# A change to a kernel

A Trainium2 kernel in Tile. Each change is traced through the code before it is run; then its result is given, and at the end why.

## The inputs

From the reference program:

~~~python
kernel_name = 'mk_gps_d1_gnn_r8_cf39e1'
~~~

The reference program's inputs, by name, type and shape:

~~~text
x: float32 [12500, 256]
src: int32 [200000]
dst: int32 [200000]
edge_weight: float32 [200000]
L0_gnn_W: float32 [256, 256]
L0_gnn_b: float32 [256]
L0_mix_Wqkv: float32 [1536, 256]
L0_mix_Wout: float32 [256, 512]
L0_mix_bout: float32 [256]
L0_ffn_gate_w: float32 [256, 8]
L0_ffn_gate_b: float32 [8]
L0_ffn_w1: float32 [8, 256, 1024]
L0_ffn_b1: float32 [8, 1024]
L0_ffn_w2: float32 [8, 1024, 256]
L0_ffn_b2: float32 [8, 256]
~~~

## The kernel

This version passes the check below. Parts that the changes do not touch are left out, as marked.

~~~python
from contextlib import ExitStack
import concourse.bass as bass
import concourse.tile as tile
from concourse import mybir
from concourse.bass import ds
from concourse._compat import with_exitstack
F32 = mybir.dt.float32
F32R = mybir.dt.float32r
BF = mybir.dt.bfloat16
I32 = mybir.dt.int32
AF = mybir.ActivationFunctionType
OP = mybir.AluOpType
AX = mybir.AxisListType
PSUM = bass.MemoryType.PSUM
DRAM = bass.MemoryType.DRAM
Off = bass.IndirectOffsetOnAxis
N, D, NE = 12500, 256, 200000
H, DH = 8, 64
E, F, CAP = 8, 1024, 1954
EPS = 1e-5
B = 115
NB = -(-N // B)
NL = N - (NB - 1) * B
NP = NB * B
R = 128
NT = -(-N // R)
RL = N - (NT - 1) * R
NS = -(-NB // 4) * 4
EB = 125
EC = NE // EB
CT = 16
NCH = EC // CT
RC = 48
CH = (0, 16, 46, NCH)
TB = (0, 2, 6, 16)
LCAP = TB[-1] * 128
# ... lines 37 to 43 stand in the diff
RBR = NOJOB + JR
W = 4
WAVES = (6, 9, 13, 17, 22)
WEND = 10
HOT = 4096.0
BIG = 1.0e6
FMAX = 3.4028234663852886e38
MAGIC = 12582912.0
@with_exitstack
def gps_layer(ctx: ExitStack, tc: tile.TileContext, x, src, dst, ew, gW, gb, Wqkv, Wout, bout,
              gate_w, gate_b, w1, b1, w2, b2, out):
    nc = tc.nc
    V, S, G, T, SY = nc.vector, nc.scalar, nc.gpsimd, nc.tensor, nc.sync
    ctx.enter_context(tc.manual_schedule())
    cst = ctx.enter_context(tc.tile_pool(name="cst", bufs=1))
    dram = ctx.enter_context(tc.tile_pool(name="dram", bufs=1, space=DRAM))
    xn_d = dram.tile([NT * R, D], F32, name="xn_d")
    h_d = dram.tile([NP, D], F32, name="h_d")
    b1_d = dram.tile([E, 128, F // 128], F32, name="b1_d")
    b2_d = dram.tile([E, 2, D], F32, name="b2_d")
    xt_d = dram.tile([NT, 128, 4 * R], F32, name="xt_d")
    L_d = dram.tile([LRR // RC, 2 * RC], F32, name="L_d")
    rb_d = dram.tile([RBR, RW], F32, name="rb_d")
# ... lines 67 to 70 left out
    ident = cst.tile([128, 128], F32, name="ident")
    V.tensor_scalar(ident, dif, 0.0, None, op0=OP.is_equal)
    identb = cst.tile([128, 128], BF, name="identb")
    V.tensor_copy(identb, ident)
    lows = cst.tile([128, 128], BF, name="lows")
    V.tensor_scalar(lows, dif, 0.0, None, op0=OP.is_gt)
    V.scalar_tensor_tensor(lows, identb, HOT, lows, op0=OP.mult, op1=OP.add)
    lowi = cst.tile([128, 128], BF, name="lowi")
    V.tensor_scalar(lowi, dif, 0.0, None, op0=OP.is_ge)
# ... lines 80 to 84 left out
    V.tensor_copy(io4, iof[:, :, None].to_broadcast([128, 128, 4]))
    ut_i = cst.tile([128, CT, CT + 1], I32, name="ut_i")
    G.iota(ut_i, pattern=[[-1, CT], [1, CT + 1]], base=0, channel_multiplier=0)
    U = cst.tile([128, CT, CT + 1], BF, name="U")
    V.tensor_scalar(U, ut_i, 0.0, None, op0=OP.is_gt)
    brow = cst.tile([2, 2, D], F32, name="brow")
    for k, a in enumerate((gb, bout)):
        SY.dma_start(brow[:, k], bcast(a, 2, D))
    V.tensor_add(brow[:, 0], brow[:, 0], brow[:, 1])
    bhl = cst.tile([2, D], F32R, name="bhl")
    bh = cst.tile([2, D], F32R, name="bh")
    V.tensor_copy(bh, brow[:, 0])
    first = cst.tile([2, 1], F32, name="first")
    V.tensor_copy(first, ident[:2, :1])
    V.tensor_tensor(brow[:, 1], brow[:, 0], bh, op=OP.subtract)
    V.tensor_tensor(brow[:, 0], bh, brow[:, 1], op=OP.subtract)
    V.scalar_tensor_tensor(bhl, brow[:, 0], first, brow[:, 1], op0=OP.mult, op1=OP.add)
    ones2 = cst.tile([2, 128], F32R, name="ones2")
    V.tensor_copy(ones2, onesb[:2])
    epsc = cst.tile([128, 1], F32, name="epsc")
    V.memset(epsc, EPS)
    nhot = cst.tile([128, 1], F32, name="nhot")
    V.memset(nhot, -HOT)
# ... lines 108 to 113 stand in the diff
            for c in range(2):
                T.matmul(p, lhs(h, c), rhs(k, c), start=(first and i == 0 and c == 0), stop=(last and i == 2 and c == 1))
    Mw = cst.tile([128, 2, 2, D], F32R, name="Mw")
    ga = ctx.enter_context(tc.tile_pool(name="ga", bufs=2))
    zr = ga.tile([128, 512], F32, name="zr", bufs=1)
    G.memset(zr, 0.0)
    def zero_fill(v):
        v = v.rearrange("a b -> (a b)").rearrange("(p q) -> p q", p=128)
        per = v.shape[1]
        for q in range(0, per, 512):
            n = min(per, q + 512) - q
            SY.dma_start(v[:, q:q + n], zr[:, :n])
            yield
    WgT = cst.tile([128, 2, 2, D], F32R, name="WgT")
    ecst = ctx.enter_context(ExitStack())
    ep = ecst.enter_context(tc.tile_pool(name="ep", bufs=1))
    key = ep.tile([EB, EC], F32, name="key")
    sbh = ep.tile([EB, EC], BF, name="sbh")
    wv = ep.tile([EB, EC], F32, name="wv")
    SY.dma_start(wv, ew.rearrange("(p c) -> p c", p=EB))
    with tc.tile_pool(name="ep0", bufs=1) as ep0:
        si = ep0.tile([EB, EC], I32, name="si")
        di = ep0.tile([EB, EC], I32, name="di")
        SY.dma_start(si, src.rearrange("(p c) -> p c", p=EB))
        SY.dma_start(di, dst.rearrange("(p c) -> p c", p=EB))
# ... lines 139 to 141 left out
        V.tensor_scalar(sb, sf, 1.0 / B, -(B - 1) / (2 * B), op0=OP.mult, op1=OP.add)
        V.tensor_scalar(sb, sb, MAGIC, None, op0=OP.add)
        V.tensor_scalar(sb, sb, MAGIC, None, op0=OP.subtract)
        V.tensor_copy(sbh, sb)
        V.scalar_tensor_tensor(sf, sb, -float(B), sf, op0=OP.mult, op1=OP.add)
        V.tensor_copy(key, di)
        V.scalar_tensor_tensor(key, key, 128.0, sf, op0=OP.mult, op1=OP.add)
# ... lines 149 to 170 left out
    def sort_one(c):
# ... lines 172 to 174 left out
        V.tensor_tensor(d["O"], io4[:EB, None, :NS].to_broadcast([EB, 4, NS, 4]), wide(sbh[:, cs], NS),
                        op=OP.is_equal)
    def sort_hot(c):
        d = C[c]
        d["pf"] = sps.tile([NS, CT + 1], F32, name="pq")
        for t in range(CT):
            T.matmul(d["pf"], d["O"][:, t // 4, :, t % 4], U[:EB, t, :], start=(t == 0), stop=(t == CT - 1))
        d["oi"] = so.tile([NS, 1], I32, name="oi", bufs=6)
        of = so.tile([NS, 1], F32, name="of")
        V.tensor_scalar(of, cnt[:, 0:1], float(LCAP), 2.0, op0=OP.min, op1=OP.mult)
        V.tensor_add(d["oi"], of, lbase)
    def sort_sum(c):
        d = C[c]
        pf = d.pop("pf")
        d["cc"] = so.tile([NS, CT], BF, name="cc")
        S.activation(d["cc"], pf[:, :CT], AF.Copy)
# ... lines 191 to 194 left out
    def sort_count(c, g):
        d = C[c]
        pc = d["pc", g] = sps.tile([EB, 4, NS], F32, name="pc")
        T.matmul(pc, lows[:EB, :EB], d["O"][:, g].rearrange("p s t -> p t s"), start=True, stop=False)
        for t in range(4):
            T.matmul(pc[:, t, :], d["cc"][:, 4 * g + t:4 * g + t + 1].to_broadcast([NS, EB]),
                     identb[:NS, :NS], start=False, stop=(t == 3))
    def sort_mask(c, g):
# ... lines 203 to 205 left out
        S.activation(d["cb"][:, g].rearrange("p s t -> p t s"), d.pop(("pc", g)), AF.Relu, bias=nhot[:EB])
    def sort_fold(c):
        d = C[c]
        cb = d.pop("cb")
        d["f2"] = so.tile([EB, 4, NS // 2, 4], BF, name="f2")
        V.tensor_tensor(d["f2"], cb[:, :, :NS // 2], cb[:, :, NS // 2:], op=OP.add)
    def sort_rank(c):
        d = C[c]
        f2 = d.pop("f2")
# ... lines 215 to 220 left out
    def sort_hit(c):
        d = C[c]
        d["R"] = so.tile([EB, 4, RC, 4], BF, name="R")
        V.tensor_tensor(d["R"], io4[:EB, None, :RC].to_broadcast([EB, 4, RC, 4]), wide(d["rk"], RC), op=OP.is_equal)
        d["Rm"] = so.tile([EB, 4, 4, RC, 2], F32, name="Rm")
    def sort_value(c, k):
        d = C[c]
        cs = slice(c * CT, (c + 1) * CT)
        V.tensor_tensor(d["Rm"][:, :, :, :, k], d["R"].rearrange("p g r t -> p g t r"),
                        (key, wv)[k][:, cs].rearrange("p (g t) -> p g t", t=4)[:, :, :, None].to_broadcast([EB, 4, 4, RC]),
                        op=OP.mult)
    def sort_wide(c, u):
# ... lines 233 to 236 left out
        S.activation(d["Of"][:, us].rearrange("p g t s -> p g s t"), d["O"][:, us], AF.Copy)
    def sort_place(c, u):
# ... lines 239 to 241 left out
        for t in range(4 * u, 4 * u + 4):
            T.matmul(d["pm"], d["Of"][:, u, t % 4, :], d["Rm"][:, u, t % 4], start=(t == 0), stop=(t == CT - 1))
    def sort_take(c):
        d = C[c]
        d["ms"] = so.tile([NS, RC, 2], F32, name="ms", bufs=3)
        S.activation(d["ms"], d.pop("pm"), AF.Copy)
    def sort_store(c):
        d = C.pop(c)
# ... lines 250 to 261 left out
    def sort_gen():
        for i in range(NCH + 3):
            for s, st in enumerate(STEPS):
                for f, back, *a in st:
                    if 0 <= i - back < NCH:
                        f(i - back, *a)
                yield (i - 2 if s >= 2 else i - 3), COST[s]
    sg = sort_gen()
    with tc.tile_pool(name="zp", bufs=2) as zp:
        xg, mv, rs, xn = {}, {}, {}, {}
        def ln_load(g):
            nb = min(4, NT - g)
            xg[g] = zp.tile([R, 4, D], F32, name="xg", bufs=3)
            if g + nb < NT:
                SY.dma_start(xg[g][:, :nb], x[g * R:(g + nb) * R].rearrange("(b p) d -> p b d", p=R))
                return
            V.memset(xg[g][:, nb - 1], 0.0)
            if nb > 1:
                SY.dma_start(xg[g][:, :nb - 1], x[g * R:(NT - 1) * R].rearrange("(b p) d -> p b d", p=R))
            SY.dma_start(xg[g][:RL, nb - 1], x[(NT - 1) * R:])
        def ln_stats(g):
            nb = min(4, NT - g)
            st = zp.tile([R, 4, 6], F32, name="st")
            mv[g] = zp.tile([R, 4, 2], F32, name="mv")
            for b in range(nb):
                V.bn_stats(st[:, b], xg[g][:, b])
            for b in range(nb):
                V.bn_aggr(mv[g][:, b], st[:, b])
            rs[g] = zp.tile([R, 2, 4], F32, name="rs")
            S.activation(rs[g][:, 0, :nb], mv[g][:, :nb, 1], AF.Sqrt, bias=epsc[:R])
        def ln_norm(g):
            nb = min(4, NT - g)
            r = rs.pop(g)
            V.reciprocal(r[:, 0, :nb], r[:, 0, :nb])
            V.scalar_tensor_tensor(r[:, 1, :nb], mv.pop(g)[:, :nb, 0], -1.0, r[:, 0, :nb], op0=OP.mult, op1=OP.mult)
            xn = zp.tile([R, 4, D], F32, name="xn")
            for b in range(nb):
                S.activation(xn[:, b], xg[g][:, b], AF.Identity, bias=r[:, 1, b:b + 1], scale=r[:, 0, b:b + 1])
            xg.pop(g)
            SY.dma_start(xn_d[g * R:(g + nb) * R].rearrange("(b p) d -> p b d", p=R), xn[:, :nb])
        def ln_gen():
            ln_load(0)
            ln_load(4)
            for g in range(0, NT + 4, 4):
                if g < NT:
                    ln_stats(g)
                yield
                if 0 <= g - 4 < NT:
                    ln_norm(g - 4)
                if g + 8 < NT:
                    ln_load(g + 8)
                yield
        zg = ln_gen()
        next(zg)
        for a, v in ((wg, gW.rearrange("(a p) c -> p a c", p=128)), (wo, Wout.rearrange("(a p) c -> p a c", p=128)),
# ... lines 317 to 319 left out
            SY.dma_start(a, v)
        sdone0 = lns = 0
        for k, _ in sg:
# ... lines 323 to 325 left out
            while lns < 58 * sdone0 / (8 * CH[1]):
# ... lines 327 to 330 left out
    at = wcst.enter_context(tc.tile_pool(name="at", bufs=2, side="right"))
    aps = ctx.enter_context(tc.tile_pool(name="aps", bufs=1, space=PSUM))
    ml, gt, sel, acc, old = {}, {}, {}, {}, {}
    LEAD = 10
    now = dict(P=0.0, E=0.0, V=0.0, A=0.0)
    def spend(cost):
        for k, c in zip("EVA", cost):
            if c:
                now[k] = max(now[k], now["P"]) + c
    def fits(cost):
        return all(now[k] <= now["P"] + 1500 for k, c in zip("EVA", cost) if c)
# ... lines 342 to 353 left out
    def lists(k, q):
# ... lines 355 to 359 left out
        SY.dma_start(mt[:, :ng].rearrange("p a b c -> p a (b c)"), lv)
# ... lines 361 to 371 left out
    def fetch(k, i):
# ... lines 373 to 377 left out
        now["P"] = max(now["P"], now["E"] - 8000, now["V"] - 8000) + 1045
    def select(k, i):
# ... lines 380 to 382 left out
        V.tensor_scalar(sel[i], iof[:, :B], ml[k, "sl", q][:, j, t:t + 1], ml[k, "mt", q][:, j, t, 1:2],
                        op0=OP.is_equal, op1=OP.mult)
# ... lines 385 to 388 left out
    def load_old(k, p):
        if k and 2 * p < NB:
            old[p] = ga.tile([B, 2, D], F32, name="old")
            v, n = rows_of(h_d, p)
            SY.dma_start(old[p][:, :n], v)
    def keep(k, p):
        v, n = rows_of(h_d, p)
        e = ga.tile([B, 2, D], F32, name="new")
        a = acc.pop(p)
        if k:
            V.tensor_tensor(e[:, :n], a[:, :n], old.pop(p)[:, :n], op=OP.add)
            spend((0, 600, 0))
        else:
            S.activation(e[:, :n], a[:, :n], AF.Copy)
            spend((0, 0, 550))
        SY.dma_start(v, e[:, :n])
    def gather(k, beside):
# ... lines 406 to 414 left out
        for i in range(nt):
# ... lines 416 to 430 left out
            T.matmul(acc[p][:, t // tb], sel.pop(i), gt.pop(i), start=(t % tb == 0), stop=(t % tb == tb - 1))
# ... lines 432 to 437 left out
    def attn_gen():
        cent = wp.tile([128, 128], F32, name="cent")
        V.tensor_copy(cent, ident)
# ... lines 441 to 443 left out
        for a in range(8):
            p = aps.tile([128, 2, 128], F32, name="kvp")
            for c in range(2):
                T.matmul(p[:, c, :], wkv[:, a, c * 128:(c + 1) * 128], cent, start=True, stop=True)
            split(WkvT[:, 0, :, a * 128:(a + 1) * 128], WkvT[:, 1, :, a * 128:(a + 1) * 128], p)
            yield (440, 400, 400)
        for a in range(2):
            p = aps.tile([128, 2, 128], F32, name="kvp")
            for c in range(2):
                T.transpose(p[:, c, :], wg[:, a, c * 128:(c + 1) * 128], ident)
            split(WgT[:, 0, :, a * 128:(a + 1) * 128], WgT[:, 1, :, a * 128:(a + 1) * 128], p)
            yield (250, 400, 400)
        for a in range(4):
            p = aps.tile([128, 2, 128], F32, name="kvp")
            for c in range(2):
                T.transpose(p[:, c, :], wo[:, c, a * 128:(a + 1) * 128], ident)
            S.activation(WoT[:, a, :], p.rearrange("p a b -> p (a b)"), AF.Copy)
            yield (250, 0, 400)
        pb = aps.tile([128, 2, 128], F32, name="kvp")
        T.transpose(pb[:, 0, :64], b1r, ident[:64, :64])
        b1t = wp.tile([128, E, F // 128], F32, name="b1t")
        S.activation(b1t.rearrange("p a b -> p (a b)"), pb[:, 0, :64], AF.Copy)
        SY.dma_start(b1_d.rearrange("e p f -> p e f"), b1t)
        b2h = wp.tile([E, 2, D], F32R, name="b2h")
        split(b2h[:, 0], b2h[:, 1], b2r)
        SY.dma_start(b2_d, b2h.bitcast(F32))
        yield (150, 300, 500)
        dots = aps.tile([128, 4, 128], F32, name="dots")
        xa, xt, sq, kv, ss = {}, {}, {}, {}, {}
        def load(b):
            xa[b] = at.tile([R, D], F32, name="xa", bufs=4)
            SY.dma_start(xa[b], xn_d[b * R:(b + 1) * R])
        def turn(b):
            p = px[b] = aps.tile([128, 2, R], F32, name="kvp") if "x" not in px else px["x"].tile(
                [128, 2, R], F32, name="py" if b % 2 else "pl")
            a = xa.pop(b)
            for c in range(2):
                T.transpose(p[:, c, :], a[:, c * 128:(c + 1) * 128], ident)
            xt[b] = at.tile([128, 2, 2, R], F32R, name="axt", bufs=3)
            S.activation(xt[b][:, 0], p, AF.Copy)
# ... lines 484 to 490 stand in the diff
            p = (px["x"] if u and "x" in px else aps).tile([R, 512], F32, name="kvp")
            mul3(p, lambda h, c: xt[b][:, h, c, :], lambda h, c: WkvT[:, h, c, u * 512:(u + 1) * 512])
            S.activation(sq[b][:, u * 8:u * 8 + 8, :].rearrange("p a b -> p (a b)"), p, AF.Square)
            S.activation(kv[b][:, u], p, AF.Copy)
        def var(b):
            ss[b] = at.tile([R, 16], F32, name="ss")
            V.tensor_reduce(ss[b], sq.pop(b), axis=AX.X, op=OP.add)
            V.tensor_scalar(ss[b], ss[b], 1.0 / DH, EPS, op0=OP.mult, op1=OP.add)
            V.tensor_tensor(ss[b][:, :8], ss[b][:, :8], ss[b][:, 8:], op=OP.mult)
            S.activation(ss[b][:, :8], ss[b][:, :8], AF.Sqrt)
        def scale(b):
            s = ss.pop(b)
            V.reciprocal(s[:, :8], s[:, :8])
            v = kv[b][:, 1].rearrange("p (a b) -> p a b", a=8)
            V.tensor_tensor(v, v, s[:, :8, None].to_broadcast([R, 8, DH]), op=OP.mult)
        def dot(b, hh):
            for h in hh:
                hs = slice(h * 128, h * 128 + 128)
                T.matmul(dots[:, h, :], kv[b][:, 0, hs], kv[b][:, 1, hs], start=(b == 0 and h == 0),
                         stop=(b == NT - 1 and h == 3), skip_group_check=True)
        def is_tile(b):
            return 0 <= b < NT
        load(0)
        load(1)
        for i in range(NT + 3):
            if i + 2 < NT:
                load(i + 2)
            if is_tile(i):
# ... lines 519 to 525 stand in the diff
            if is_tile(i - 2):
                var(i - 2)
            if is_tile(i - 3):
# ... lines 529 to 535 stand in the diff
            if is_tile(i - 3):
                dot(i - 3, (2, 3))
            yield (440, 650, 0)
        db = at.tile([128, 4, 128], F32, name="sq")
        V.memset(db, 0.0)
        for u in range(2):
            us = slice(u * 64, u * 64 + 64)
            S.activation(db[us, :, us], dots[us, :, us], AF.Copy, scale=1.0 / N)
        Tt = at.tile([128, 4, D], F32, name="kv", bufs=3)
        yield (0, 0, 0)
        for h in range(4):
            p = aps.tile([128, D], F32, name="kvp")
            T.matmul(p, db[:, h, :], Wq[:, h, :], start=True, stop=True)
            S.activation(Tt[:, h, :], p, AF.Copy)
            yield (440, 0, 0)
        for c in range(2):
            p = aps.tile([128, D], F32, name="kvp")
            for h in range(4):
                T.matmul(p, Tt[:, h, c * 128:(c + 1) * 128], WoT[:, h, :], start=(h == 0), stop=(h == 3))
            split(Mw[:, 0, c, :], Mw[:, 1, c, :], p)
            yield (1750, 300, 300)
    ag = Stream(attn_gen())
    zrg = zero_fill(rb_d)
    left = [8 * (CH[k + 1] + 2) + 3 for k in range(3)]
    sdone = [sdone0]
    def beside_sort(k, i, n):
# ... lines 562 to 564 left out
        while sdone[0] < w0 + (w1 - w0) * (i + 1) / n:
            sdone[0] += 1
            spend(next(sg, (0, (0, 0, 0)))[1])
        while not ag.done and fits((1, 1, 1)):
# ... lines 569 to 576 left out
    V.tensor_scalar(ov[:, 0:1], cnt[:, 1:2], float(RC), None, op0=OP.is_gt)
    V.tensor_scalar(ov[:, 1:2], cnt[:, 0:1], float(LCAP), None, op0=OP.is_gt)
    po = sps.tile([2, NS], F32, name="pq")
    T.matmul(po, ov, ident[:NS, :NS], start=True, stop=True)
    o1 = so.tile([2, 1], F32, name="o1")
    V.tensor_reduce(o1, po, axis=AX.X, op=OP.max)
    po2 = sps.tile([1, 2], F32, name="pq")
    T.matmul(po2, o1, ident[:2, :2], start=True, stop=True)
    o2 = so.tile([1, 1], F32, name="o2")
    V.tensor_reduce(o2, po2, axis=AX.X, op=OP.max)
# ... lines 587 to 590 left out
    with tc.If(badv > 0):
        with tc.tile_pool(name="fb", bufs=1) as fb, tc.tile_pool(name="fbp", bufs=1, space=PSUM) as fbp:
# ... lines 593 to 595 left out
            with tc.For_i(0, EC) as i:
# ... lines 597 to 599 left out
                for t, a in ((s_i, src), (d_i, dst), (w_i, ew)):
                    SY.dma_start(t, a.rearrange("(c p) -> c p", p=EB)[ds(i, 1), :].rearrange("c p -> p c"))
                m = fb.tile([EB, D], F32, name="m")
                G.indirect_dma_start(out=m, out_offset=None, in_=xn_d[:, :], in_offset=Off(ap=d_i[:, :1], axis=0))
                V.tensor_scalar(m, m, w_i, None, op0=OP.mult)
# ... lines 605 to 607 left out
                T.matmul(pe, s_f.to_broadcast([EB, EB]), ident[:EB, :EB], start=True, stop=True)
                eq = fb.tile([EB, EB], F32, name="eq")
                V.tensor_scalar(eq, pe, s_f, None, op0=OP.is_equal)
                pq = fbp.tile([EB, D], F32, name="pq")
                T.matmul(pq, eq, m, start=True, stop=True)
                low = fb.tile([EB, EB], F32, name="low")
                V.tensor_scalar(low, dif[:EB, :EB], 0.0, None, op0=OP.is_lt)
                V.tensor_tensor(low, low, eq, op=OP.mult)
                du = fb.tile([EB, 1], F32, name="du")
                V.tensor_reduce(du, low, axis=AX.X, op=OP.add)
                V.tensor_scalar(du, du, BIG, None, op0=OP.mult)
# ... lines 619 to 621 left out
                G.indirect_dma_start(out=cur, out_offset=None, in_=h_d[:, :], in_offset=Off(ap=s_i[:, :1], axis=0))
                V.tensor_add(cur, cur, pq)
                G.indirect_dma_start(out=h_d[:, :], out_offset=Off(ap=w_x[:, :1], axis=0), in_=cur, in_offset=None,
                                     bounds_check=N - 1, oob_is_err=False)
    rp = ctx.enter_context(tc.tile_pool(name="rp", bufs=2))
    cps = ctx.enter_context(tc.tile_pool(name="cps", bufs=1, space=PSUM))
    px["x"] = cps
    gwt = rp.tile([128, 2, E], F32, name="gwt", bufs=1)
    SY.dma_start(gwt, gate_w.rearrange("(a p) e -> p a e", p=128))
    gbt = rp.tile([128, E], F32, name="gbt", bufs=1)
    SY.dma_start(gbt, bcast(gate_b, 128, E))
    rev = rp.tile([128, E], F32, name="rev", bufs=1)
    V.tensor_scalar(rev, iof[:, :E], -1.0, float(E), op0=OP.mult, op1=OP.add)
    lim = rp.tile([128, E], F32, name="lim", bufs=1)
    V.tensor_scalar(lim, iof[:, :E], float(ES), float(CAP), op0=OP.mult, op1=OP.add)
    base = rp.tile([128, E], F32, name="base", bufs=1)
    V.tensor_scalar(base, iof[:, :E], float(ES), -1.0, op0=OP.mult, op1=OP.add)
    tok = rp.tile([128, 1], F32, name="tok", bufs=1)
    G.iota(tok, pattern=[[1, 1]], base=1, channel_multiplier=1, allow_small_or_imprecise_dtypes=True)
    there = rp.tile([128, 1], F32, name="there", bufs=1)
    V.tensor_scalar(there, tok, float(RL), None, op0=OP.is_le)
    RG = 4
# ... lines 644 to 649 stand in the diff
        return a[:, :, None].to_broadcast([R, RG, E])
    def bce(a):
        return a[:R, None, :].to_broadcast([R, RG, E])
    def nr(q):
        return min(RG, NT - q * RG)
    def load_pair(i):
        A["xt", i] = rp.tile([128, 2, 2, 2, R], F32R, name="xt", bufs=3)
        SY.dma_start(A["xt", i].rearrange("p b h a r -> p b (h a r)").bitcast(F32),
                     xt_d[2 * i:2 * i + 2].rearrange("b p f -> p b f"))
        for k, v in (("h", h_d), ("e", x)):
            e = A[k, i] = rp.tile([R, 2, D], F32, name=k, bufs=3)
            if 2 * i + 2 < NT:
                SY.dma_start(e, v[2 * i * R:(2 * i + 2) * R].rearrange("(b p) d -> p b d", p=R))
                continue
            V.memset(e[:, 1], 0.0)
            SY.dma_start(e[:, 0], v[2 * i * R:(2 * i + 1) * R])
            SY.dma_start(e[:RL, 1], v[(2 * i + 1) * R:N])
    def turn_h(i):
        h = A.pop(("h", i))
        p = A["ph", i] = cps.tile([128, 2, 2, R], F32, name="pl")
# ... lines 670 to 678 stand in the diff
        py = A["py", i]
        xt, ht = A["xt", i], A["ht", i]
        mul3(py[:, b], lambda h, c: xt[:, b, h, c, :], lambda h, c: Mw[:, h, c, :], last=False)
        mul3(py[:, b], lambda h, c: ht[:, h, b, c, :], lambda h, c: WgT[:, h, c, :], first=False, last=False)
        T.matmul(py[:, b], ones2[:, :R], bhl, start=False, stop=True)
# ... lines 684 to 721 stand in the diff
    def logit(i):
        pl = A["pl", i] = aps.tile([R, 2, E], F32, name="dots")
        lt = A.pop(("lt", i))
        for b in range(2):
            for c in range(2):
                T.matmul(pl[:, b], lt[:, b, c, :], gwt[:, c, :], start=(c == 0), stop=(c == 1))
    def bias(i):
        q, j = i // 2, i % 2 * 2
        if j == 0:
            A["lg", q] = rp.tile([R, RG, E], F32, name="lg")
            if nr(q) < RG:
                V.memset(A["lg", q], 0.0)
        V.tensor_tensor(A["lg", q][:, j:j + 2], A.pop(("pl", i)), bce(gbt)[:, :2], op=OP.add)
    def soft(q):
        lg = A["lg", q]
        mx = rp.tile([R, RG], F32, name="mx")
        V.tensor_reduce(mx, lg, axis=AX.X, op=OP.max)
        V.tensor_tensor(lg, lg, bc(mx), op=OP.subtract)
# ... lines 740 to 746 stand in the diff
        V.reciprocal(sm, sm)
        V.tensor_tensor(lg, lg, bc(sm), op=OP.mult)
        V.tensor_reduce(pr, lg, axis=AX.X, op=OP.max)
        V.tensor_tensor(t3, lg, bc(pr), op=OP.is_equal)
        V.tensor_tensor(t3, t3, bce(rev), op=OP.mult)
        V.tensor_reduce(sm, t3, axis=AX.X, op=OP.max)
        oh = A["oh", q] = rp.tile([R, RG, E], F32, name="oh", bufs=3)
        V.tensor_tensor(oh, bce(rev), bc(sm), op=OP.is_equal)
        if q == NG - 1:
            n = nr(q)
            V.tensor_scalar(oh[:, n - 1], oh[:, n - 1], there[:R], None, op0=OP.mult)
            if n < RG:
                V.memset(oh[:, n:], 0.0)
        ohb = A["ohb", q] = rp.tile([R, 2 * RG + 1, E], BF, name="ohb")
        V.memset(ohb, 0.0)
        V.tensor_copy(ohb[:, RG:2 * RG], oh)
    def place(q):
        ohb = A.pop(("ohb", q))
        pp = A["pp", q] = aps.tile([R, RG + 1, E], F32, name="dots")
        T.matmul(pp, lowi[:R, :R], ohb[:, RG:], start=True, stop=False)
        for d in range(1, RG + 1):
            T.matmul(pp, onesb[:R, :R], ohb[:, RG - d:2 * RG + 1 - d], start=False, stop=(d == RG))
    def slot(q):
        pp, oh, row = A.pop(("pp", q)), A.pop(("oh", q)), A["row", q]
        t3 = rp.tile([R, RG, E], F32, name="t4")
        s = rp.tile([R, RG], F32, name="rsl")
        e_ = rp.tile([R, RG], F32, name="rsm")
        V.tensor_tensor(t3, pp[:, :RG], bce(base), op=OP.add)
        V.tensor_tensor(base[:R], base[:R], pp[:, RG], op=OP.add)
        V.tensor_tensor(t3, t3, oh, op=OP.mult)
        V.tensor_reduce(s, t3, axis=AX.X, op=OP.add)
        V.tensor_tensor(t3, oh, bce(lim), op=OP.mult)
        V.tensor_reduce(e_, t3, axis=AX.X, op=OP.add)
        V.tensor_tensor(e_, s, e_, op=OP.is_ge)
# ... lines 781 to 787 stand in the diff
        if not (0 <= q < NG and j < nr(q)):
            return
        G.indirect_dma_start(out=rb_d[:, :], out_offset=Off(ap=A["si", q][:, j:j + 1], axis=0),
                             in_=A["row", q][:, j], in_offset=None, bounds_check=NOJOB - 1, oob_is_err=False)
        now["P"] += 1045
# ... lines 793 to 799 stand in the diff
            return kept[0] * B >= min(N, 2 * (i + 1) * R) or kept[0] == NB
        for i in range(2):
            while not ready(i):
                yield None
            load_pair(i)
            yield (0, 0, 0)
        for i in range(npair + 1):
# ... lines 807 to 833 stand in the diff
                yield None
            for k in range(2 * q, min(2 * q + 2, npair)):
                turn(k)
                yield (500, 0, 0)
                turned(k)
                yield (0, 0, 600)
# ... lines 840 to 845 stand in the diff
            yield (0, 1000, 0)
            place(q)
            yield (200, 0, 0)
            slot(q)
            yield (0, 1000, 0)
            sends.extend((q, j) for j in range(nr(q)))
    done = rp.tile([1, E], F32, name="done", bufs=1)
    V.memset(done, 0.0)
    incl = rp.tile([1, E, E], F32, name="incl", bufs=1)
    V.tensor_tensor(incl, iof[:1, :E, None].to_broadcast([1, E, E]), iof[:1, None, :E].to_broadcast([1, E, E]),
                    op=OP.is_ge)
    est = rp.tile([1, E], F32, name="est", bufs=1)
    V.tensor_scalar(est, iof[:1, :E], float(ES), -1.0, op0=OP.mult, op1=OP.add)
    def todo(counts, last):
        av, fl = rp.tile([1, E], F32, name="av"), rp.tile([1, E], F32, name="fl")
        V.tensor_tensor(av, counts, est, op=OP.subtract)
        if last:
            V.tensor_scalar(av, av, float(CAP), float(JR - 1), op0=OP.min, op1=OP.add)
        else:
            V.tensor_scalar(fl, av, float(CAP), float(JR - 1), op0=OP.is_ge, op1=OP.mult)
            V.scalar_tensor_tensor(av, av, float(CAP), fl, op0=OP.min, op1=OP.add)
        V.tensor_scalar(av, av, 1.0 / JR, -(JR - 1) / (2.0 * JR), op0=OP.mult, op1=OP.add)
        V.tensor_scalar(av, av, MAGIC, None, op0=OP.add)
        V.scalar_tensor_tensor(av, av, MAGIC, done, op0=OP.subtract, op1=OP.subtract)
        return av
    def choose(counts, n, last):
        def t(name, *sh):
            return rp.tile([1, *sh], F32, name=name)
        av = todo(counts, last)
        pr, cm, ej, tj, dj = t("pr", E), t("cm", W, E), t("ej", W), t("tj", W), t("dj", W)
        x3 = t("x3", E, E)
        w3 = t("w3", W, E)
        V.tensor_tensor(x3, incl, av[:, None, :].to_broadcast([1, E, E]), op=OP.mult)
        V.tensor_reduce(pr, x3, axis=AX.X, op=OP.add)
        jj = iof[:1, :W]
        V.tensor_tensor(cm, pr[:, None, :].to_broadcast([1, W, E]), jj[:, :, None].to_broadcast([1, W, E]), op=OP.is_le)
        V.tensor_reduce(ej, cm, axis=AX.X, op=OP.add)
        V.tensor_tensor(w3, cm, pr[:, None, :].to_broadcast([1, W, E]), op=OP.mult)
        V.tensor_reduce(tj, w3, axis=AX.X, op=OP.max)
        V.tensor_tensor(w3, ej[:, :, None].to_broadcast([1, W, E]), iof[:1, None, :E].to_broadcast([1, W, E]), op=OP.is_equal)
        V.tensor_tensor(w3, w3, done[:, None, :].to_broadcast([1, W, E]), op=OP.mult)
        V.tensor_reduce(dj, w3, axis=AX.X, op=OP.add)
        V.tensor_tensor(dj, dj, tj, op=OP.subtract)
        V.tensor_tensor(dj, dj, jj, op=OP.add)
        job = rp.tile([1, 2, W], I32, name="job", bufs=3)
        V.tensor_scalar(tj, ej, float(ES), None, op0=OP.mult)
        V.scalar_tensor_tensor(tj, dj, float(JR), tj, op0=OP.mult, op1=OP.add)
        V.tensor_scalar(job[:, 0], tj, float(NOJOB), None, op0=OP.min)
        V.tensor_scalar(job[:, 1], ej, float(E - 1), None, op0=OP.min)
        V.tensor_tensor(pr, pr, av, op=OP.subtract)
        V.tensor_scalar(pr, pr, -1.0, float(n), op0=OP.mult, op1=OP.add)
        V.tensor_scalar(pr, pr, 0.0, None, op0=OP.max)
        V.tensor_tensor(pr, pr, av, op=OP.min)
        V.tensor_tensor(done, done, pr, op=OP.add)
        spend((0, 2200, 0))
        return job
    JB = {}
    fx = {}
    def job_load(n, job, k):
        rv = nc.sync.value_load(job[0:1, 0, k:k + 1], min_val=0, max_val=NOJOB)
        ev = nc.sync.value_load(job[0:1, 1, k:k + 1], min_val=0, max_val=E - 1)
        xp = fx["pool"]
        rt = xp.tile([128, 2, RW], F32, name="rt", bufs=3)
        SY.dma_start(rt, rb_d[ds(rv, JR)].rearrange("(a p) c -> p a c", p=128))
        b1t = xp.tile([128, 8], F32, name="b1t", bufs=3)
        SY.dma_start(b1t, b1_d[ds(ev, 1)].rearrange("e p f -> p (e f)"))
        b2t = xp.tile([2, D], F32R, name="b2t", bufs=3)
        SY.dma_start(b2t.bitcast(F32), b2_d[ds(ev, 1)].rearrange("e h d -> (e h) d"))
        JB[n] = dict(rt=rt, ev=ev, b1=b1t, b2=b2t)
    def w_load(n, k, p):
        j = JB[n]
        t = j["ws", k, p] = fx["pool"].tile([128, 2, 256], F32, name="ws", bufs=6)
        if k == 1:
            SY.dma_start(t, w1[ds(j["ev"], 1), :, p * 256:p * 256 + 256].rearrange("e (a p) f -> p (e a) f", p=128))
        else:
            SY.dma_start(t, w2[ds(j["ev"], 1), p * 256:p * 256 + 256].rearrange("e (a p) d -> p (e a) d", p=128))
    def w_part(n, k, p, lo):
        j = JB[n]
        if k == 1:
            if p == 0 and not lo:
                j["w1"] = fx["pool"].tile([128, 2, 2, F], F32R, name="w1h", bufs=1)
            w = j["w1"][:, :, :, p * 256:p * 256 + 256]
        else:
            if p == 0 and not lo:
# ... lines 930 to 947 stand in the diff
    def job_up(n, p):
        j = JB[n]
        if p == 0:
            j["h"] = fx["pool"].tile([128, 2, 8, JR], F32R, name="hT", bufs=1)
        j["ph", p] = ph = (cps if p % 2 else aps).tile([128, 2, JR], F32, name="kvp")
        for u in range(2):
            f = 2 * p + u
            mul3(ph[:, u], lambda h, c: j["w1"][:, h, c, f * 128:(f + 1) * 128],
                 lambda h, c: j["x"][:, h, c].rearrange("p i r -> p (i r)"))
    def h_part(n, p, lo):
        j = JB[n]
        fs = slice(2 * p, 2 * p + 2)
        if not lo:
            hf = j["hf", p] = fx["pool"].tile([128, 2, JR], F32, name="hf", bufs=3)
            for u in range(2):
                S.activation(hf[:, u], j["ph", p][:, u], AF.Relu, bias=j["b1"][:, 2 * p + u:2 * p + u + 1])
        half(lo, j["h"][:, 0, fs], j["h"][:, 1, fs], j["hf", p])
    def job_down(n, p):
        j = JB[n]
        if p == 0:
            j["py"] = cps.tile([128, 2, D], F32, name="jy")
        for i in range(2):
            if p == 0:
                T.matmul(j["py"][:, i], ones2, j["b2"], start=(i == 0), stop=False, skip_group_check=True)
            for f in (2 * p, 2 * p + 1):
                for h, w in HL:
                    T.matmul(j["py"][:, i], j["h"][:, h, f, i * 128:i * 128 + 128], j["w2"][:, w, f, :], start=False,
                             stop=(p == 3 and i == 1 and f == 7 and (h, w) == HL[-1]), skip_group_check=True)
    def y_part(n):
# ... lines 977 to 983 stand in the diff
        y, rt = j["y"][:, i], j["rt"][:, i]
        if i == 0:
# ... lines 986 to 993 stand in the diff
        V.tensor_scalar(v, y, -FMAX, -1.0e4, op0=OP.is_lt, op1=OP.mult)
        V.tensor_tensor(u, u, v, op=OP.add)
# ... lines 996 to 1002 stand in the diff
                             bounds_check=N - 1, oob_is_err=False)
        now["P"] += 1045
        if i:
            del JB[n]
    def jobs(n0, n1, load):
        def is_job(n):
            return n0 <= n < n1
        while not load(n0):
            yield None
        yield (0, 0, 0)
        for t in range(8 * n0 - 12, 8 * n1 + 5):
            n, s = divmod(t, 8)
            if is_job(n):
                if s < 4:
# ... lines 1017 to 1022 stand in the diff
            if r < 4 and is_job(m):
                w_part(m, 2, r, True)
            if r >= 4 and is_job(m + 1):
                w_part(m + 1, 1, r - 4, True)
            if s == 7 and is_job(n + 1):
                x_part(n + 1, True)
            m, r = divmod(t - 2, 8)
            if r < 4 and is_job(m):
                h_part(m, r, True)
            last = n == n1
            if s in (1, 3) and n - 2 in JB:
                for i in range(2) if last else (s == 3,):
                    job_put(n - 2, int(i))
            if last and s in (1, 2) or not last and s in (4, 7) and is_job(n - 1):
                job_out(n - 1, int(s in (2, 7)))
            if last and s in (3, 4):
                job_put(n - 1, s - 3)
            yield (1400, 1300, 0)
            if s < 4 and is_job(n):
                w_part(n, 2, s, False)
            if s >= 4 and is_job(n + 1):
                w_part(n + 1, 1, s - 4, False)
            if s == 6 and is_job(n + 1):
                x_part(n + 1, False)
            m, r = divmod(t - 1, 8)
            if r < 4 and is_job(m):
                h_part(m, r, False)
            if s == 0 and is_job(n - 1):
                y_part(n - 1)
            if s == 7 and is_job(n + 2):
                load(n + 2)
            m, r = divmod(t + 4, 8)
            if r < 4 and is_job(m):
                w_load(m, 2, r)
            if r >= 4 and is_job(m + 1):
                while not load(m + 1):
                    yield None
                w_load(m + 1, 1, r - 4)
            yield (0, 0, 1350)
    NJ = W * len(WAVES) + WEND
    def job_gen():
        wave = None
        got = 0
        def load(n):
            nonlocal got, wave
            if n in JB:
                return True
            if n == got:
                k = n // W
                q = sent[0]
                if q < (WAVES[k] if k < len(WAVES) else NG):
                    return False
                w = min(W, NJ - n)
                wave = choose(snap[q - 1], w, q == NG)
                got += w
            job_load(n, wave, n % W)
            return True
        yield from jobs(0, NJ, load)
    streams = [Stream(f()) for f in (row_gen, route_gen, job_gen)]
    def work(limit):
        n = 0
        while n < limit and fits((1, 1, 1)):
            n += 1
            if not ag.done:
                if ag.step():
                    continue
                if ag.done:
                    wcst.close()
# ... lines 1091 to 1098 stand in the diff
            return
    def beside_second(i, n):
        kept[0] = max(0, (i - 1) // (2 * (TB[3] - TB[2])) * 2)
        work(4)
    gather(2, beside_second)
    kept[0] = NB
    while sends or not all(g.done for g in streams):
        now["P"] += 1045
        work(4)
    av = todo(base[:1], True)
    nl = rp.tile([1, 1], F32, name="nl")
    V.tensor_reduce(nl, av, axis=AX.X, op=OP.add)
    V.tensor_scalar(nl, nl, 1.0 / W, (W - 1) / (2.0 * W), op0=OP.mult, op1=OP.add)
    V.tensor_scalar(nl, nl, MAGIC, None, op0=OP.add)
    nw = rp.tile([1, 1], I32, name="nw")
    V.tensor_scalar(nw, nl, MAGIC, None, op0=OP.subtract)
    nv = nc.values_load(nw[0:1, 0:1], min_val=0, max_val=E * (CAP // JR + 1) // W)
    with tc.For_i(0, nv):
        wave = choose(base[:1], W, True)
        def load(n):
            if n not in JB:
                job_load(n, wave, n)
            return True
# ... lines 1122 to 1140 left out
~~~

## The check

Each version is built for the chip and then run in the instruction-level simulator with its race detector on. The run must end, and the outputs must be finite and agree with the reference within bounds. A version can fail by a data race, a semaphore race, a deadlock, NaN or inf, wrong values, a read of memory that it has not written, or a refusal by the build. The simulator fills memory that was never written with NaN and refuses most reads of bytes that still belong to an earlier tile. Tile gives a tile its slot at its first write; tiles of one tag take their slots in the order in which the code first writes them, while other ready work may be reordered; a deadlock over slots is found when the kernel is built.

## Change 1, to the kernel above

~~~diff
--- before.py
+++ after.py
@@ -37,7 +37,7 @@
 LROW = LCAP + RC
 LRR = -(-NS * LROW // (64 * RC)) * 64 * RC
 GB = 12
-RW = 2 * D + 2
+RW = D + 4
 ES = 2048
 JR = 256
 NOJOB = E * ES
@@ -108,6 +108,11 @@
     def split(hi, lo, v):
         S.activation(hi, v, AF.Copy)
         V.tensor_tensor(lo, v, hi, op=OP.subtract)
+    def half(lo, h, l, v):
+        if lo:
+            V.tensor_tensor(l, v, h, op=OP.subtract)
+        else:
+            S.activation(h, v, AF.Copy)
     HL = ((0, 0), (0, 1), (1, 0))
     def mul3(p, lhs, rhs, first=True, last=True):
         for i, (h, k) in enumerate(HL):
@@ -484,7 +489,7 @@
         def low(b):
             V.tensor_tensor(xt[b][:, 1], px.pop(b), xt[b][:, 0], op=OP.subtract)
             SY.dma_start(xt_d[b], xt[b].rearrange("p h a r -> p (h a r)").bitcast(F32))
-        def half(b, u):
+        def project(b, u):
             if u == 0:
                 kv[b] = at.tile([R, 2, 512], F32, name="kv", bufs=3)
                 sq[b] = at.tile([R, 16, DH], F32, name="sq")
@@ -519,7 +524,7 @@
                 turn(i)
                 yield (250, 0, 300)
             if is_tile(i - 1):
-                half(i - 1, 0)
+                project(i - 1, 0)
             if is_tile(i):
                 low(i)
             yield (1330, 340, 1050)
@@ -529,7 +534,7 @@
                 dot(i - 3, (0, 1))
             yield (440, 1300, 100)
             if is_tile(i - 1):
-                half(i - 1, 1)
+                project(i - 1, 1)
             yield (1330, 0, 1050)
             if is_tile(i - 2):
                 scale(i - 2)
@@ -644,6 +649,7 @@
     NG = -(-NT // RG)
     A = {}
     snap = {}
+    when = {}
     sent = [0]
     kept = [0]
     def bc(a):
@@ -670,9 +676,10 @@
         for b in range(2):
             for c in range(2):
                 T.transpose(p[:, b, c, :], h[:, b, c * 128:(c + 1) * 128], ident)
-    def turned_h(i):
-        ht = A["ht", i] = rp.tile([128, 2, 2, 2, R], F32R, name="ht")
-        split(ht[:, 0], ht[:, 1], A.pop(("ph", i)))
+    def turned_h(i, lo):
+        if not lo:
+            A["ht", i] = rp.tile([128, 2, 2, 2, R], F32R, name="ht")
+        half(lo, A["ht", i][:, 0], A["ht", i][:, 1], A["ph", i])
     def mix(i, b):
         if b == 0:
             A["py", i] = cps.tile([R, 2, D], F32, name="py")
@@ -684,38 +691,38 @@
     def stat(i):
         q, j = i // 2, i % 2 * 2
         if j == 0:
-            A["row", q] = rp.tile([R, RG, RW], F32, name="row", bufs=3)
-            A["mv", q] = rp.tile([R, RG, 2], F32, name="rmv", bufs=3)
+            A["row", q] = rp.tile([R, RG, RW], F32, name="row", bufs=4)
         row = A["row", q]
-        V.tensor_tensor(row[:, j:j + 2, D:2 * D], A.pop(("py", i)), A.pop(("e", i)), op=OP.add)
+        V.tensor_tensor(row[:, j:j + 2, :D], A.pop(("py", i)), A.pop(("e", i)), op=OP.add)
         st = rp.tile([R, 2, 6], F32, name="rst")
         for b in range(2):
-            V.bn_stats(st[:, b], row[:, j + b, D:2 * D])
+            V.bn_stats(st[:, b], row[:, j + b, :D])
         for b in range(2):
-            V.bn_aggr(A["mv", q][:, j + b], st[:, b])
+            V.bn_aggr(row[:, j + b, D:D + 2], st[:, b])
         if j + 2 == nr(q):
             n = nr(q)
             A["rs", q] = rp.tile([R, RG], F32, name="rrs")
-            S.activation(A["rs", q][:, :n], A["mv", q][:, :n, 1], AF.Sqrt, bias=epsc[:R])
+            S.activation(A["rs", q][:, :n], row[:, :n, D + 1], AF.Sqrt, bias=epsc[:R])
     def keep_rows(q):
         row, n = A["row", q], nr(q)
         if q == NG - 1:
             n -= 1
-            SY.dma_start(out[(NT - 1) * R:], row[:RL, n, D:2 * D])
-        SY.dma_start(out[q * RG * R:(q * RG + n) * R].rearrange("(b p) d -> p b d", p=R), row[:, :n, D:2 * D])
+            SY.dma_start(out[(NT - 1) * R:], row[:RL, n, :D])
+        SY.dma_start(out[q * RG * R:(q * RG + n) * R].rearrange("(b p) d -> p b d", p=R), row[:, :n, :D])
     def norm(q):
-        rs, mv, row = A.pop(("rs", q)), A.pop(("mv", q)), A["row", q]
+        rs, row = A.pop(("rs", q)), A["row", q]
         n = nr(q)
-        V.reciprocal(rs[:, :n], rs[:, :n])
+        V.reciprocal(row[:, :n, D + 1], rs[:, :n])
+        nrm = A["nrm", q] = rp.tile([R, RG, D], F32, name="nrm")
         for j in range(n):
-            V.tensor_scalar(row[:, j, :D], row[:, j, D:2 * D], mv[:, j, 0:1], rs[:, j:j + 1],
+            V.tensor_scalar(nrm[:, j], row[:, j, :D], row[:, j, D:D + 1], row[:, j, D + 1:D + 2],
                             op0=OP.subtract, op1=OP.mult)
     def turn(i):
         q, j = i // 2, i % 2 * 2
         p = A["pt", i] = aps.tile([128, 2, 2, R], F32, name="dots")
         for b in range(2):
             for c in range(2):
-                T.transpose(p[:, b, c, :], A["row", q][:, j + b, c * 128:(c + 1) * 128], ident)
+                T.transpose(p[:, b, c, :], A["nrm", q][:, j + b, c * 128:(c + 1) * 128], ident)
     def turned(i):
         A["lt", i] = rp.tile([128, 2, 2, R], F32, name="lt")
         S.activation(A["lt", i], A.pop(("pt", i)), AF.Copy)
@@ -740,7 +747,7 @@
         S.activation(lg, lg, AF.Exp)
     def pick(q):
         lg, row = A.pop(("lg", q)), A["row", q]
-        pr = row[:, :, 2 * D]
+        pr = row[:, :, D + 2]
         sm = rp.tile([R, RG], F32, name="sm")
         t3 = rp.tile([R, RG, E], F32, name="t3")
         V.tensor_reduce(sm, lg, axis=AX.X, op=OP.add)
@@ -781,7 +788,7 @@
         si = A["si", q] = rp.tile([R, RG], I32, name="rsi", bufs=3)
         V.scalar_tensor_tensor(si, e_, BIG, s, op0=OP.mult, op1=OP.add)
         for j in range(RG):
-            V.tensor_scalar(row[:, j, 2 * D + 1:2 * D + 2], tok[:R], float((q * RG + j) * R), None, op0=OP.add)
+            V.tensor_scalar(row[:, j, D + 3:D + 4], tok[:R], float((q * RG + j) * R), None, op0=OP.add)
         snap[q] = rp.tile([1, E], F32, name="snap", bufs=3)
         V.tensor_copy(snap[q], base[:1])
     def send(q, j):
@@ -793,7 +800,9 @@
         if j == nr(q) - 1:
             del A["si", q], A["row", q]
             sent[0] = q + 1
+            when[q] = now["P"]
     npair = NT // 2
+    LAG = 12000
     normed = [0]
     def row_gen():
         def ready(i):
@@ -807,27 +816,34 @@
             if i < npair:
                 turn_h(i)
                 yield (500, 0, 0)
-                turned_h(i)
+                turned_h(i, False)
             if i:
                 mix(i - 1, 1)
-                yield (1400, 600, 600)
+                yield (1400, 0, 600)
                 if i + 1 < npair:
                     while not ready(i + 1):
                         yield None
                     load_pair(i + 1)
-                while (i - 1) // 2 > sent[0] + 2:
+                q = (i - 1) // 2 - 4
+                while q >= 0 and not (q in when and when[q] + LAG <= now["P"]):
                     yield None
+            if i < npair:
+                turned_h(i, True)
+            if i:
                 stat(i - 1)
                 yield (0, 2100, 100)
             if i < npair:
                 mix(i, 0)
-                yield (1400, 0, 0)
+                yield (1400, 600, 0)
             if i and (i % 2 == 0 or i == npair):
+                while (i - 1) // 2 > fed[0] + 1:
+                    yield None
                 norm((i - 1) // 2)
                 keep_rows((i - 1) // 2)
                 normed[0] += 1
                 yield (0, 1300, 100)
     sends = []
+    due, fed = [0], [0]
     def route_gen():
         for q in range(NG):
             while normed[0] <= q:
@@ -840,6 +856,7 @@
                 logit(k)
                 yield (120, 0, 0)
                 bias(k)
+            fed[0] = q + 1
             soft(q)
             yield (0, 400, 100)
             pick(q)
@@ -930,18 +947,20 @@
                 j["w2"] = fx["pool"].tile([128, 2, 8, D], F32R, name="w2h", bufs=1)
             w = j["w2"][:, :, 2 * p:2 * p + 2]
         half(lo, w[:, 0], w[:, 1], j["ws", k, p])
-    def half(lo, h, l, v):
-        if lo:
-            V.tensor_tensor(l, v, h, op=OP.subtract)
-        else:
-            S.activation(h, v, AF.Copy)
+    def job_norm(n):
+        j = JB[n]
+        rt = j["rt"]
+        nrm = j["nrm"] = fx["pool"].tile([128, 2, D], F32, name="jn", bufs=1)
+        for i in range(2):
+            V.tensor_scalar(nrm[:, i], rt[:, i, :D], rt[:, i, D:D + 1], rt[:, i, D + 1:D + 2],
+                            op0=OP.subtract, op1=OP.mult)
     def job_turn(n):
         j = JB[n]
         j["x"] = fx["pool"].tile([128, 2, 2, 2, 128], F32R, name="xe")
         p = j["px"] = cps.tile([128, 2, 2, 128], F32, name="kvp")
         for i in range(2):
             for c in range(2):
-                T.transpose(p[:, c, i, :], j["rt"][:, i, c * 128:(c + 1) * 128], ident)
+                T.transpose(p[:, c, i, :], j["nrm"][:, i, c * 128:(c + 1) * 128], ident)
     def x_part(n, lo):
         j = JB[n]
         half(lo, j["x"][:, 0], j["x"][:, 1], j["px"])
@@ -977,7 +996,7 @@
         j = JB[n]
         j["y"] = fx["pool"].tile([128, 2, D], F32, name="y", bufs=1)
         for i in range(2):
-            S.activation(j["y"][:, i], j["py"][:, i], AF.Copy, scale=j["rt"][:, i, 2 * D:2 * D + 1])
+            S.activation(j["y"][:, i], j["py"][:, i], AF.Copy, scale=j["rt"][:, i, D + 2:D + 3])
     def job_out(n, i):
         j = JB[n]
         xp = fx["pool"]
@@ -986,8 +1005,8 @@
             j["u"] = xp.tile([128, 2, D], F32, name="u", bufs=1)
             j["tj"] = xp.tile([128, 2], I32, name="tj")
             ti = xp.tile([128, 2], F32, name="ti")
-            V.tensor_scalar(ti, j["rt"][:, :, 2 * D + 1], 0.0, BIG, op0=OP.is_equal, op1=OP.mult)
-            V.scalar_tensor_tensor(j["tj"], j["rt"][:, :, 2 * D + 1], -1.0, ti, op0=OP.add, op1=OP.add)
+            V.tensor_scalar(ti, j["rt"][:, :, D + 3], 0.0, BIG, op0=OP.is_equal, op1=OP.mult)
+            V.scalar_tensor_tensor(j["tj"], j["rt"][:, :, D + 3], -1.0, ti, op0=OP.add, op1=OP.add)
         u = j["u"][:, i]
         V.tensor_scalar(u, y, FMAX, 1.0e4, op0=OP.is_gt, op1=OP.mult)
         v = xp.tile([128, D], F32, name="v", bufs=1)
@@ -996,7 +1015,7 @@
         fin = xp.tile([128, D], I32, name="v", bufs=1)
         V.tensor_scalar(fin, y, 0.0, 0.0, op0=OP.mult, op1=OP.is_equal)
         V.copy_predicated(u, fin, y)
-        V.tensor_tensor(u, u, rt[:, D:2 * D], op=OP.add)
+        V.tensor_tensor(u, u, rt[:, :D], op=OP.add)
     def job_put(n, i):
         j = JB[n]
         G.indirect_dma_start(out=out, out_offset=Off(ap=j["tj"][:, i:i + 1], axis=0), in_=j["u"][:, i], in_offset=None,
@@ -1017,6 +1036,8 @@
                     job_up(n, s)
                 else:
                     job_down(n, s - 4)
+            if s == 4 and is_job(n + 1):
+                job_norm(n + 1)
             if s == 5 and is_job(n + 1):
                 job_turn(n + 1)
             m, r = divmod(t - 1, 8)
@@ -1091,8 +1112,9 @@
                     fx["stack"] = ctx.enter_context(ExitStack())
                     fx["pool"] = fx["stack"].enter_context(tc.tile_pool(name="xp", bufs=2, side="right"))
                 continue
-            if sends:
+            if sends and now["P"] >= due[0]:
                 send(*sends.pop(0))
+                due[0] = now["P"] + 3000
             for g in streams:
                 if not g.done and fits((1, 1, 1)):
                     g.step()
~~~

### Trace

1. Hunks in order.
- `RW` goes from 514 to 260: `rb_d` rows, tags "row" and "rt".
- `half` moves up; the inner `half` becomes `project`, with two call sites.
- New dict `when`.
- `turned_h` is split into a ScalarE half and a VectorE half; both read PSUM tag "pl" of `cps`.
- `stat`: "row" gets `bufs=4`, "rmv" is removed, the sum goes to columns `:D`, mean and variance to `D:D + 2`.
- `keep_rows` reads `:D`.
- `norm`: reciprocal into column `D + 1`; new tag "nrm".
- `turn` reads "nrm"; `pick` writes column `D + 2`; `slot` writes column `D + 3`.
- `send` records `when[q]`; `LAG = 12000`.
- `row_gen`: new waits on `when` and `fed`; `turned_h(i, True)` placed after `mix(i - 1, 1)`.
- `route_gen` sets `fed[0]`.
- New `job_norm`, tag "jn" with `bufs=1`; `job_turn` reads it.
- `y_part` and `job_out` use the new columns; `jobs` calls `job_norm` at `s == 4`.
- `work` spaces sends by `due`.

2. Counts. `NT = 98`, `RL = 12500 - 97*128 = 84`, `NG = 25`, `npair = 49`, `nr(24) = 2`. `RBR = 8*2048 + 256 = 16640`. `zero_fill(rb_d)` views 16640*260 elements over 128 partitions: 130*260 = 33800 each, exact, as 66 pieces of 512 and one of 8. The lines that step `zrg` are left out; the piece count falls from 131 to 67, and the printed `range(0, per, 512)` covers every element.

3. Is every column of a sent row written? Columns 0-255 come from the add in `stat`, 256-257 from `V.bn_aggr(row[:, j + b, D:D + 2], ...)`, 257 again from the reciprocal, 258 from `pick`, 259 from `slot`. That is all 260. For q = 24, `stat(48)` has j = 0 and fills blocks 0 and 1; `j + 2 == nr(q)` holds, so the `Sqrt` runs on `row[:, :2, D + 1]`. `send` returns unless `j < nr(q)`, so blocks 2 and 3 never leave. `turn(48)` reads `nrm[:, 0]` and `nrm[:, 1]`, both written by `for j in range(n)` with n = 2.

4. Is the variance overwritten before use? The `Sqrt` reads column 257 into `rs`; the reciprocal reads `rs` and writes column 257, so the data dependency through `rs` orders them. The two pointer scalars in `norm` are both fp32 SBUF columns starting at partition 0, element-aligned: offsets 1024 and 1028 bytes within a 1040-byte block. The reciprocal and the following `tensor_scalar` are neighbours on VectorE; the Trainium skill, "VectorE: DVE Perf Modes", warns that such a read-after-write needs a semaphore. Both accesses go through the "row" tile, so Tile tracks the dependency and adds it. The padding rows 84-127 of tile 97 get `Sqrt(var + EPS)`, which is positive and finite.

5. PSUM "pl", one slot. `turn_h(i)` writes it, ScalarE reads it, then VectorE reads it in `turned_h(i, True)`, before `turn_h(i + 1)` is traced. Could another stream take "pl" in between? The attention `turn` uses "pl" from `px["x"]`, but in `work` the streams step only once `ag.done` holds, since `if ag.step(): continue` and the final `continue` skip them. Jobs use "kvp" and "jy". The VectorE half reads `ht[:, 0]`, which the ScalarE half writes, so the two readers of the bank are ordered. `mix(i - 1, 1)` on TensorE in between writes "py", a different live tile and bank. `mix(i, 0)` needs `ht[:, 1]` and comes after `turned_h(i, True)`. At i = 0 the `if i < npair` branch runs both halves; at i = 49 neither. "ht" has two slots: ht(i) and ht(i - 1) are live, and ht(i - 2) was last read by `mix(i - 2, 1)` one trip earlier.

6. "row" slots, four. `stat(2q)` runs at i = 2q + 1, where the guard computes q - 4 and waits for `when[q - 4]`, set at the last `send` of that group. So all readers of row(q - 4) are traced before row(q) is first written: row(4) at i = 9 waits for `when[0]`; row(24) at i = 49 waits for `when[20]`. No slot cycle arises.

7. "nrm" slots, two. `norm(q)` waits until `q <= fed[0] + 1`. `fed[0] = q + 1` is set after the turns of group q, so the wait gives `fed[0] >= q - 1`: the turns of group q - 2, the slot's last readers, are traced. For q = 0 and 1 the wait passes at once on free slots.

8. Can tracing stall? `route_gen` for q needs only `normed[0] > q`. `row_gen` needs `fed` from group q - 2 and sends of group q - 4, both earlier. `now["P"]` grows by 1045 in each trip of the closing `while`, so `when[q] + LAG` and `due[0]` are reached.

9. Do slower sends overrun "rsi", "snap" or "oh" (three slots each)? row(q) needs group q - 4 fully sent, so `slot(q)` can be traced while groups q - 3 to q - 1 are still unsent. Then rsi(q) would be a fourth live tile: its VectorE write would wait for a send of group q - 3 traced later. That send reads rsi(q - 3) and row(q - 3), complete earlier, and sits on GpSimd. A cycle could come from a GpSimd instruction ahead of that send waiting on VectorE work traced after `slot(q)`; that `job_put` reads `u` traced before it, and `send` likewise, does not exclude this. The `fetch` and `select` tiles are partly left out. By rates: a group's four sends take about 4*3000-4000 model units, while its two pairs spend 2*2700 + 1300 + 2400 = 9100 VectorE units before job work, so a backlog of three groups is possible but not forced. "snap" readers: `choose(snap[q - 1])` uses `q = sent[0]`, and snap(q) can replace snap(q - 3) only while `sent[0]` is at least q - 3, which may be read as snap(q - 4) at worst. Tile releases a tile only after all its traced readers, so a `choose` firing at a lag of three groups keeps that snap's slot held, and a build deadlock on VectorE would need all three slots held by snaps still to be read. The `LAG` guard makes row(q) start 12000 units after group q - 4 is sent, time for about three or four further sends, and `slot(q)` comes two pairs later, by which time `sent[0]` has advanced to about q - 2.

10. Jobs. `job_norm(n + 1)` at s = 4 needs `JB[n + 1]`. For n0, t starts at 8*n0 - 12, after `load(n0)`; s = 4 with n = n0 - 1 follows. Others are loaded by t = 8n at the latest, where `r >= 4` loops on `load(m + 1)` with m = n. "jn" is written at t = 8n + 4 and read at 8n + 5, so one slot suffices. Empty slots of `rb_d` are zero: (0 - 0)*0 = 0, and column 259 equal to 0 adds `BIG`, dropped by `bounds_check`. The values equal the old ones: same operation on the same fp32 mean and reciprocal.

11. Space per partition. "row": 3*8224 becomes 4*4160, plus "nrm" 2*4096, net about +160 bytes. "rt": 3*4112 becomes 3*2080, plus "jn" 2048, a fall. PSUM tags are unchanged.

12. Weighing. Columns, shapes and the "row", "nrm", "jn" and "pl" lifetimes close on printed lines. The riskiest new access is the first write of row(q) into a reused slot, closed by the `when[q] + LAG` wait. The remaining exposure is a slot deadlock on "snap" or "rsi" under delayed sends, which step 9 finds possible only at a lag the guard makes unlikely. The forecast is a pass.

Verdict before the run: it passes the check (chance of passing: 70 in 100).

### Result

The version passed the check.

## Why change 1 passed

A near version deadlocked:

~~~text
DeadlockException: Deadlock detected!
Tile nrm_24973 (needed by I-24974, InstTensorScalarPtr from kernel.py::718) is waiting for a slot of tag 'nrm' (without tag= or offset=, a tile's tag is its name) of pool 'rp' (bufs=2); all of that tag's slots are held by nrm_24591, nrm_24784.
Tile g_25079 (needed by I-25082, InstDMACopy from kernel.py::381) is waiting for a slot of tag 'g' (without tag= or offset=, a tile's tag is its name) of pool 'ga' (bufs=12); all of that tag's slots are held by g_24880, g_24903, g_24913, g_24922, g_24944, g_24965, g_24979, g_24986, g_25003, g_25025, g_25046, g_25067.
[cut]
~~~

From that version to this one:

~~~diff
--- before.py
+++ after.py
@@ -837,4 +837,6 @@
                 yield (1400, 600, 0)
             if i and (i % 2 == 0 or i == npair):
+                while (i - 1) // 2 > fed[0] + 1:
+                    yield None
                 norm((i - 1) // 2)
                 keep_rows((i - 1) // 2)
@@ -842,5 +844,5 @@
                 yield (0, 1300, 100)
     sends = []
-    due = [0]
+    due, fed = [0], [0]
     def route_gen():
         for q in range(NG):
@@ -855,4 +857,5 @@
                 yield (120, 0, 0)
                 bias(k)
+            fed[0] = q + 1
             soft(q)
             yield (0, 400, 100)
~~~

The new tag "nrm" was the weakest place. It has two slots (`rp` has `bufs=2`). `norm(q)` in `row_gen` writes it on VectorE, and the transposes of `turn` in `route_gen`, a separately stepped stream, read it. Before the change, `norm` wrote into "row", which the wait on `sent[0]` guarded.

The rule comes from the check and the message: a tile gets its slot at its first write, so a third "nrm" needs the oldest one released by its readers. `while (i - 1) // 2 > fed[0] + 1` holds `norm(q)` until `fed[0] >= q - 1`. `fed[0] = q + 1` follows a group's last `turn`, so the readers of group q - 2 are traced first.

The near version lacks both lines. There nrm_24973, needed by I-24974, an `InstTensorScalarPtr` (the `tensor_scalar` in `norm`, the only writer of that tag), waits on slots held by nrm_24591 and nrm_24784. The message is cut before the cycle closes. Likely the transposes that free nrm_24591 stand behind TensorE work that needs VectorE results queued after I-24974, such as `mix` needing `ht[:, 1]`. The wait of g_25079 likely follows from this: the gather's matmuls need `sel` from the stalled VectorE. That deadlock is found at build, so nothing reaches a chip. The passing version on a chip: not run.

The trace in hindsight. Step 7 decided it: it derived `fed[0] >= q - 1` and closed the "nrm" slots on the line that the near version lacks. Step 12 ranked "row" as the riskiest access, while the near run points to "nrm".

Step 11, "net about +160 bytes", omits the removed "rmv", 3*32 = 96 bytes; the net is +64.

Step 9 closed "rsi" and "snap" on a guess about rates, with `fetch` and `select` partly left out. Its closing figure is also off by one: if the three slots are taken in turn, as the step assumes, `sent[0]` at q - 2 already lets `choose` read snap(q - 3) after snap(q) is traced, so that value does not close "snap". The build settles it: no slot deadlock arises. Step 2 rested on the unseen stepping of `zrg`; the pass shows no unwritten read of `rb_d` in the simulator.

To carry over. When a change adds a pool tag that one interleaved generator writes and another reads, count how many tiles the writer can run ahead. Find the wait that keeps that lead within `bufs`, keyed to a counter set after the last reader is traced.
